# A change to a kernel

A Trainium2 kernel in Tile for eight cores. Each change is traced through the code before it is run; then its result is given, and at the end why.

## The inputs

From the reference program:

~~~python
kernel_name = 'mk_seq_preln_d2_jaxref_r8_d79041'
~~~

The reference program's inputs, by name, type and shape, before any split over the cores:

~~~text
L0_attn_x: bfloat16 [1, 2048, 128]
L0_attn_Wq: bfloat16 [128, 128]
L0_attn_Wk: bfloat16 [128, 128]
L0_attn_Wv: bfloat16 [128, 128]
L0_attn_Wo: bfloat16 [128, 128]
L0_ffn_router_w: bfloat16 [8, 128]
L0_ffn_gate_w: bfloat16 [8, 352, 128]
L0_ffn_up_w: bfloat16 [8, 352, 128]
L0_ffn_down_w: bfloat16 [8, 128, 352]
L1_attn_w_qkv: bfloat16 [128, 3072]
L1_attn_w_conv: bfloat16 [16, 1, 13, 1]
L1_attn_w_fc: bfloat16 [1024, 128]
L1_attn_b_fc: bfloat16 [128]
L1_ffn_gate_w: bfloat16 [8, 128]
L1_ffn_wg: bfloat16 [8, 64, 128]
L1_ffn_wu: bfloat16 [8, 64, 128]
L1_ffn_wd: bfloat16 [8, 128, 64]
L1_ffn_sg: bfloat16 [64, 128]
L1_ffn_su: bfloat16 [64, 128]
L1_ffn_sd: bfloat16 [128, 64]
~~~

## The kernel

This version passes the check below. Parts that the changes do not touch are left out, as marked.

~~~python
import numpy as np
import ml_dtypes
import concourse.bass as bass
from concourse import mybir
BF = mybir.dt.bfloat16
FH = mybir.dt.float16
F32 = mybir.dt.float32
ACT = mybir.ActivationFunctionType
ALU = mybir.AluOpType
AX = mybir.AxisListType
LNEXP = "natural_log_exp_and_others"
GROUPS = [list(range(8))]
CORES = ("core_a", "core_b", "hbm")
NEG = -30000.0
def input_shard_spec():
    return {
        "L0_ffn_gate_w": (CORES, None, None),
        "L0_ffn_up_w": (CORES, None, None),
        "L0_ffn_down_w": (CORES, None, None),
        "L1_attn_w_fc": (CORES, None),
        "L1_ffn_wg": (CORES, None, None),
        "L1_ffn_wu": (CORES, None, None),
        "L1_ffn_wd": (CORES, None, None),
    }
def _slopes():
    return np.power(2.0, -8.0 * np.linspace(0.0, 1.0, 16)).astype(np.float32)
def _tables():
# ... lines 28 to 31 left out
    kc[..., 5] = 1.0
    pos = (128 * np.arange(3)[None, :] + np.arange(128)[:, None] - 192).astype(np.float32)
    al = -pos[:, :, None] * sl[None, None, :]
    hi = al.astype(b).astype(np.float32)
    mid = (al - hi).astype(b).astype(np.float32)
    lo = (al - hi - mid).astype(b).astype(np.float32)
    kc[..., 1], kc[..., 2], kc[..., 3] = hi, mid, lo
    i = np.arange(128)
    a, j = i[:, None] % 32, np.arange(32)[None, :]
    msk = np.concatenate([np.where(j >= a, 0.0, NEG), np.where(j < a, 0.0, NEG)], axis=1)
    k, q = i[:, None], i[None, :]
    tri = np.concatenate([np.where(k >= q, 0.0, NEG), np.where(k < q, 0.0, NEG)], axis=1)
    win = np.concatenate([np.where(k >= q, 2.0, 0.0), np.where(k < q, 2.0, 0.0)], axis=1)
    cb = np.concatenate([kc.reshape(128, 384), msk, tri], axis=1)
    selm = np.zeros((128, 2, 16), np.float32)
    for r in range(6):
# ... lines 48 to 52 left out
    for p in range(8):
        vt[p, 64 * (p % 2) : 64 * (p % 2) + 64, 2] = 1.0
    vt[7, :, 1] = NEG
    rs = np.zeros((8, 16, 2, 128), np.float32)
    for p in range(8):
        for m in range(128):
            r, row = m // 16, m % 16
            if r == p - 1 and 6 <= row < 12:
                rs[p, row, 0, m] = 1.0
            if r == p + 1 and row < 6:
                rs[p, row, 1, m] = 1.0
    ch = np.concatenate([win, selm.reshape(128, 32)], axis=1)
    return cb, ch, vt, rs.reshape(8, 16, 256)
def kernel(tc, ins, outs):
    nc = tc.nc
    out = outs[0]
    V, S, G, T = nc.vector, nc.scalar, nc.gpsimd, nc.tensor
# ... lines 70 to 74 left out
    vpad = nc.dram_tensor("vpad_scratch", [2368], FH)
    ET = mybir.EngineType
    with tc.sbuf_pool(name="sb", bufs=1) as sb, tc.psum_pool(name="ps", bufs=1) as pp, tc.manual_schedule(
        engines={ET.PE, ET.Activation, ET.DVE, ET.Pool}
    ):
        def ps(shape, dt=F32, tag="ps", bufs=6, name="pst"):
            return pp.tile(shape, dt, tag=tag, bufs=bufs, name=name)
        def acc(shape, dt=F32, name="acc"):
            return pp.tile(shape, dt, tag="acc", bufs=2, name=name)
        def st(shape, dt, name):
            return sb.tile(shape, dt, name=name)
        def rt(shape, dt, tag, bufs):
            return sb.tile(shape, dt, name=tag, tag=tag, bufs=bufs)
        def mm(o, l, r, start=True, stop=True):
            T.matmul(o, lhsT=l, rhs=r, start=start, stop=stop, skip_group_check=True)
        pid = nc.sync.partition_id()
        x3 = st([128, 3, 128], BF, "x3")
        xin = ins["L0_attn_x"]
        wl0 = st([128, 4, 128], BF, "wl0")
        for i, n in enumerate(("Wq", "Wk", "Wv")):
            S.dma_start(out=wl0[:, i, :], in_=ins["L0_attn_" + n][:, :])
        cb = st([128, 704], BF, "cb")
        S.dma_start(out=cb[:], in_=cb_d[:, :])
        nc.sync.dma_start(out=x3[:, 0:2, :], in_=xin[0, bass.ds(pid * 256, 256), :].rearrange("(t p) c -> p t c", p=128))
        nc.sync.dma_start(out=x3[:, 2, :], in_=xin[0, bass.ds((pid * 256 + 256) % 2048, 128), :])
        kconst = cb[:, 0:384].rearrange("p (c h e) -> p c h e", c=3, h=16)
        msk64 = cb[:, 384:448].rearrange("p (a b) -> p a b", a=2)
# ... lines 102 to 114 left out
        vt = st([128, 3], F32, "vt")
        nc.sync.dma_start(out=vt[:], in_=vt_d[bass.ds(pid, 1), :, :].rearrange("o p t -> (o p) t"))
        nc.sync.dma_start(out=wl0[:, 3, :], in_=ins["L0_attn_Wo"][:, :])
        qkvw = st([128, 3, 128], BF, "qkvw")
        nc.sync.dma_start(
            out=qkvw[:],
            in_=ins["L1_attn_w_qkv"][:, :].rearrange("c (t n) -> c t n", t=3)[:, :, bass.ds(pid * 128, 128)],
        )
        wfc = st([128, 128], BF, "wfc")
# ... lines 124 to 136 left out
        rselh = st([16, 256], FH, "rselh")
        nc.sync.dma_start(out=rselh[:], in_=rs_d[bass.ds(pid, 1), :, :].rearrange("o p t -> (o p) t"))
        bfc = st([128, 128], BF, "bfc")
        nc.sync.dma_start(out=bfc[:], in_=ins["L1_attn_b_fc"][:].unsqueeze(0).broadcast_to((128, 128)))
        S.preload_act_table_set(LNEXP)
        identf = st([128, 128], F32, "identf")
        G.memset(identf[:], 1.0)
        G.affine_select(out=identf[:], in_=identf[:], pattern=[[1, 128]], compare_op=ALU.is_equal, fill=0.0, base=0, channel_multiplier=-1)
        ident = st([128, 128], BF, "ident")
        V.tensor_copy(ident[:], identf[:])
        zer = st([128, 512], BF, "zer")
        V.memset(zer[:], 0.0)
        cen_t = st([128, 128], BF, "cen")
        V.tensor_scalar(cen_t[:], identf[:], -1.0 / 128, None, op0=ALU.add)
        cen = cen_t[:]
        identh = st([128, 128], FH, "identh")
        V.tensor_copy(identh[:], identf[:])
        mT = st([128, 256], BF, "mT")
        V.memset(mT[:], 0.0)
# ... lines 156 to 160 left out
        qp = qk[:, :, 0:16, :]
        kp = qk[:, :, 16:32, :]
        V.memset(qk[:, 0:2, 0:16, 24:32], 0.0)
        V.memset(qk[:, 0:2, 0:16, 25:29], 1.0)
        vaug = st([128, 3, 16, 17], FH, "vaug")
        V.memset(vaug[:, :, :, 16:17], 1.0)
        ones32 = st([128, 64], F32, "ones32")
        V.memset(ones32[:], 1.0)
        i13 = st([64, 64], F32, "i13")
        V.tensor_scalar(i13[:], identf[0:64, 0:64], 3.25, None, op0=ALU.mult)
        blk4 = st([128, 4], F32, "blk4")
        for hh in range(4):
            G.memset(blk4[32 * hh : 32 * hh + 32, :], 0.0)
            G.memset(blk4[32 * hh : 32 * hh + 32, hh : hh + 1], 1.0)
        abd = st([64, 64], F32, "abd")
        V.memset(abd[:], 0.0)
        xna = st([128, 2, 132], FH, "xna")
        V.memset(xna[:, :, 128:132], 1.0)
        vz = st([1, 128], FH, "vz")
        V.memset(vz[:], 0.0)
# ... lines 181 to 185 left out
        for t in range(13):
            if t == 6:
                G.tensor_scalar(vph[:, t : t + 1], wcv[:, 12 - t : 13 - t], 1.0, None, op0=ALU.add)
            else:
                G.tensor_copy(vph[:, t : t + 1], wcv[:, 12 - t : 13 - t])
        nc.sync.dma_start(out=vpad[0:127].unsqueeze(0), in_=vz[0:1, 0:127])
        nc.sync.dma_start(out=vpad[127:2367].rearrange("(h n) -> h n", h=16), in_=vph[:, 0:140])
        band = st([128, 16, 140], FH, "band")
        vsrc = bass.AP(tensor=vpad[:].tensor, offset=0, ap=[[1, 128], [1, 2240]])
        nc.sync.dma_start(out=band[:].rearrange("p h n -> p (h n)"), in_=vsrc)
        jrev = st([128, 128], FH, "jrev")
        G.memset(jrev[:], 1.0)
        G.affine_select(out=jrev[:], in_=jrev[:], pattern=[[1, 128]], compare_op=ALU.is_equal, fill=0.0, base=-127, channel_multiplier=1)
# ... lines 199 to 201 left out
        G.affine_select(out=sel0[:], in_=sel0[:], pattern=[[1, 8], [0, 128]], compare_op=ALU.is_equal, fill=0.0, base=0, channel_multiplier=-1)
        wa = st([128, 8, 1088], BF, "wa")
        wb_own = st([128, 512], FH, "wb_own")
        wb = st([128, 8, 512], FH, "wb")
        wc_own = st([128, 256], BF, "wc_own")
        wc = st([128, 8, 256], BF, "wc")
        xe_own = st([128, 16], FH, "xe_own")
        xT = st([128, 8, 16], FH, "xT")
        a2a_own = st([64, 8, 130], F32, "a2a_own")
        a2a = st([64, 8, 130], F32, "a2a")
        g_own = st([128, 128], FH, "g_own")
        gall = st([128, 8, 128], FH, "gall")
        y_own = [st([128, 128], BF, f"y_own{c}") for c in range(2)]
        yall = [st([128, 8, 128], BF, f"yall{c}") for c in range(2)]
        with tc.collective(
            replica_groups=GROUPS,
            shared_outs=[wa[:], wb[:], wc[:], xT[:], a2a[:], gall[:], yall[0][:], yall[1][:]],
            sems=8,
        ) as cc:
            def allgather(k, dst, src):
                inc = cc.remote_dma_broadcast_einops(dst[:], src[:], remote_sem=cc.sems[k], repeat="R p f -> S p R f")
                cc.wait_inc(cc.sems[k], inc, acquire=[dst[:]])
            def run(tasks):
                for t in tasks:
                    t()
            def warm(n, t=None):
                w_ = ps([128, 512], name="warm") if t is None else t
                w2 = w_[:] if len(w_.shape) == 2 else w_[:].rearrange("p a b -> p (a b)")
                for _ in range(n):
                    mm(w2, ident[:, 0 : w_.shape[0]], zer[:, 0 : w2.shape[1]])
            qkvT = st([128, 3, 128], BF, "qkvT")
            fown = st([128, 2, 128], FH, "fown")
            shT = st([128, 2, 128], BF, "shT")
            rwT = st([128, 16], F32, "rwT")
            rwb = st([128, 16], BF, "rwb")
            wr0 = st([128, 8], F32, "wr0")
            xTf = st([128, 256], F32, "xTf")
            woT = st([128, 128], F32, "woT")
            th = st([128, 16, 12], FH, "th")
            bt = {}
            def b_gu_t(t, n):
                tp = ps([128, 352], BF, name="tp")
                for j in range(4):
                    T.transpose(tp[:, 88 * j : 88 * j + 88], t[:, j, :], ident[0:88, 0:88])
                bt[n] = tp
            def b_gu_c(n, o):
                S.copy(wa_own[:, o : o + 352], bt[n][:])
            def b_down_t():
                tp = ps([128, 3, 128], BF, name="tp")
                for j in range(3):
                    m = 96 if j == 2 else 128
                    T.transpose(tp[0:m, j, :], down_own[:, 128 * j : 128 * j + m], ident[:])
                bt["d"] = tp
            def b_down_c():
                tp = bt["d"]
                S.copy(wa_own[:, 704:960], tp[:, 0:2, :].rearrange("p a b -> p (a b)"))
                S.copy(wa_own[0:96, 960:1088], tp[0:96, 2, :])
                allgather(0, wa, wa_own)
            def b_qkvT():
                tp = ps([128, 4, 128], BF, name="tp")
                for i in range(3):
                    T.transpose(tp[:, i, :], qkvw[:, i, :], ident[:])
                T.transpose(tp[:, 3, :], wl0[:, 3, :], ident[:])
                S.copy(qkvT[:], tp[:, 0:3, :])
                S.copy(woT[:], tp[:, 3, :])
            def b_m():
                for hp in range(2):
                    m_ps = ps([128, 256], name="m_ps")
                    r = slice(64 * hp, 64 * hp + 64)
                    mm(m_ps[:, 0:128], qkvT[r, 0, :], qkvT[r, 1, :], start=True)
                    mm(m_ps[:, 128:256], qkvT[r, 1, :], qkvT[r, 0, :], start=False)
                    S.activation(wb_own[:, 256 * hp : 256 * hp + 256], m_ps[:], ACT.Copy, scale=0.125)
                allgather(1, wb, wb_own)
            def b_f():
                for hp in range(2):
                    f_ps = ps([128, 128], name="f_ps")
                    r = slice(64 * hp, 64 * hp + 64)
                    mm(f_ps[:], qkvT[r, 2, :], wfc[r, :])
                    S.copy(fown[:, hp, :], f_ps[:])
            def b_wc():
                tp = ps([128, 4, 128], BF, name="tp")
                T.transpose(tp[:, 0, :], f1w[:], ident[:])
                T.transpose(tp[:, 1, :], shw[:], ident[:])
                T.transpose(tp[0:64, 2, :], wds[:, 0, :], ident[:])
                T.transpose(tp[64:128, 2, :], wds[:, 0, :], ident[:])
                T.transpose(tp[0:64, 3, :], wds[:, 1, :], ident[:])
                f1T = st([128, 256], BF, "f1T")
                S.copy(f1T[:], tp[:, 0:2, :].rearrange("p a b -> p (a b)"))
                S.copy(wc_own[:, 128:256], tp[:, 2, :])
                S.copy(shT[0:64, 1, :], tp[0:64, 3, :])
                bt["f1T"] = f1T
            def b_wc2():
                f1T = bt["f1T"]
                c_ps = ps([128, 256], name="cen_ps")
                mm(c_ps[:], cen, f1T[:])
                S.copy(wc_own[:, 0:128], c_ps[:, 0:128])
                S.copy(shT[:, 0, :], c_ps[:, 128:256])
                allgather(2, wc, wc_own)
            def b_rw():
                tp = ps([128, 16], BF, name="tp")
                T.transpose(tp[:], rw[:], ident[0:16, 0:16])
                S.copy(rwb[:], tp[:])
            def b_rw2():
                c_ps = ps([128, 16], name="rw_ps")
                mm(c_ps[:], cen, rwb[:])
                S.copy(rwT[:], c_ps[:])
                o_ps = ps([128, 8], name="wr_ps")
                mm(o_ps[:], wof[:], rwT[:, 0:8])
                S.copy(wr0[:], o_ps[:])
                S.copy(xTf[:], xTb[:, 0:2, :].rearrange("p a b -> p (a b)"))
            def b_th():
                th_ps = ps([128, 16, 12], name="th_ps")
                mm(th_ps[:, :, 0:6], rselh[:, 0:128], band[0:16, :, 128:134])
                mm(th_ps[:, :, 6:12], rselh[:, 128:256], band[0:16, :, 122:128])
                S.copy(th[:], th_ps[:])
            def ln_stats(a, name):
                mv = st([128, 2], F32, name + "_mv")
                bs = st([128, 6], F32, name + "_bs")
                V.bn_stats(bs[:], a)
                V.bn_aggr(mv[:], bs[:])
                ve = st([128, 1], F32, name + "_ve")
                V.tensor_scalar(ve[:], mv[:, 1:2], 1e-5, None, op0=ALU.add)
                rstd = st([128, 1], F32, name + "_rstd")
                G.tensor_tensor(rstd[:], ve[:], mhalf[:], op=ALU.pow)
                return mv, rstd
            warm(6)
            G.tensor_copy(wof[:], wl0[:, 3, :])
            w_ps = ps([128, 384], BF, name="w_ps")
# ... lines 330 to 342 left out
            wcl = st([128, 384], BF, "wcl")
            V.tensor_tensor(wcl[:], wc_ps[:], wch[:], op=ALU.subtract)
            mv0 = st([128, 3, 2], F32, "mv0")
            for c in range(3):
# ... lines 347 to 349 left out
            thr = st([128, 3], F32, "thr")
            V.tensor_scalar(thr[:], mv0[:, :, 1], 1e-5, 1e-12, op0=ALU.add, op1=ALU.mult)
            V.tensor_scalar(qk[:, 2, 16:32, 28], qk[:, 2, 16:32, 24], vt[:, 1:2], None, op0=ALU.mult)
            r_pss = []
            for c in range(3):
# ... lines 355 to 363 left out
            def tr4(src, dst, eng):
                tp = ps([128, 4, 128], BF, name="tp")
                for g in range(4):
                    T.transpose(tp[:, g, :], src[:, 4 * g : 4 * g + 4, :], ident[:])
                (S.copy if eng is S else V.tensor_copy)(dst, tp[:])
# ... lines 369 to 404 left out
            mts = {}
            def max_mm(c, g2, hp):
                tiles = mts[c, g2, hp] = []
                for hh in (2 * hp, 2 * hp + 1):
# ... lines 409 to 412 left out
                for gi in range(2):
                    g = 2 * g2 + gi
                    for I in range(4):
                        for hh, s_ps in tiles:
# ... lines 417 to 421 left out
                            )
            def max_red(c, g2, hp):
                for hh, s_ps in mts[c, g2, hp]:
                    h0 = 8 * g2 + hh
                    V.tensor_reduce(nm[:, c, h0 : h0 + 5 : 4], s_ps[:], axis=AX.X, op=ALU.max, negate=True)
            def max_fin(c):
                V.tensor_copy(qp[:, c, :, 24], nm[:, c, :])
                V.tensor_tensor(qp[:, c, :, 29], nm[:, c, :], qp[:, c, :, 24], op=ALU.subtract)
            o_pss = [acc([128, 16, 17], name=f"o_ps{c}") for c in range(2)]
            pend = []
            def st_pair(c, g2, hp, engs=None):
                tiles = []
                late = g2 == 1 or hp == 1
# ... lines 435 to 462 left out
            def pv(n):
                for _ in range(n):
                    c, g2, hh, pT = pend.pop(0)
                    for gi in range(2):
                        h = 4 * (2 * g2 + gi) + hh
                        for seg in range(2):
                            mm(o_pss[c][:, h, :], pT[:, gi, seg, :], vaug[:, c + seg, h, :], start=c not in seen, stop=True)
                            seen.add(c)
# ... lines 471 to 576 left out
            def gmm(i):
                c, units, m = work[i]
                g_ps = ps([128, 4, 128], name="g_ps")
                for k, (e, j) in enumerate(units):
                    mm(g_ps[0:m, k, :], wa[:, e, 128 * j : 128 * j + m], xb[:, c, :], start=(k == 0))
                sg = rt([128, 4, 128], BF, "sg", 4)
                S.activation(sg[0:m], g_ps[0:m], ACT.Silu)
                gs[i] = sg
            def umm(i):
                c, units, m = work[i]
                u_ps = ps([128, 4, 128], name="u_ps")
                for k, (e, j) in enumerate(units):
                    mm(u_ps[0:m, k, :], wa[:, e, 352 + 128 * j : 352 + 128 * j + m], xm[:, c, e, :], start=(k == 0))
                hb = rt([128, 4, 128], BF, "hb", 5)
                V.tensor_tensor(hb[0:m], u_ps[0:m], gs[i][0:m], op=ALU.mult)
                hbs[i] = hb
            def down(i):
                c, units, m = work[i]
                if i % 6 == 0:
                    y_pss.append(acc([128, 128], name="y_ps"))
                for k, (e, j) in enumerate(units):
                    mm(
                        y_pss[c][:], hbs[i][0:m, k, :], wa[0:m, e, 704 + 128 * j : 832 + 128 * j],
                        start=(i % 6 == 0 and k == 0), stop=(i % 6 == 5 and k == 3),
                    )
            def xmask(c, e4):
                b_ps = ps([128, 4, 128], name="b_ps")
                for k in range(4):
                    mm(b_ps[:, k, :], sel0[:, 4 * e4 + k, :], mT[:, 128 * c : 128 * c + 128], start=(k == 0))
                S.copy(xmm[:, c, 4 * e4 : 4 * e4 + 4, :], b_ps[:])
            def xmul(c, e4):
                v_ = slice(4 * e4, 4 * e4 + 4)
                V.tensor_tensor(xm[:, c, v_, :], xmm[:, c, v_, :], xb[:, c, :].unsqueeze(1).broadcast_to((128, 4, 128)), op=ALU.mult)
# ... lines 610 to 642 left out
            def post2a(c):
                V.tensor_tensor(x2[:, c, :], y_pss[c][:], x1[:, c, :], op=ALU.add)
                sts.append(ln_stats(x2[:, c, :], f"l1{c}"))
            def post2b(c):
                mv, rstd = sts[c]
                V.tensor_scalar(xna[:, c, 0:128], x2[:, c, :], mv[:, 0:1], rstd[:], op0=ALU.subtract, op1=ALU.mult)
# ... lines 649 to 664 left out
            e_ps = ps([128, 16], name="e_ps")
            wt = acc([128, 512], name="wt")
            warm(6, wt)
            mm(e_ps[:], xna[:, 0, 0:128], selm[:, 0:16], start=True, stop=False)
            mm(e_ps[:], xna[:, 1, 0:128], selm[:, 16:32], start=False, stop=True)
            V.tensor_copy(xe_own[:], e_ps[:])
            allgather(3, xT, xe_own)
            G.tensor_tensor(x2b[:], x2[:], bfc[:].unsqueeze(1).broadcast_to((128, 2, 128)), op=ALU.add)
            xt_ps = ps([128, 2, 128], FH, name="xt_ps")
            xr_ps = ps([128, 2, 128], name="xr_ps")
            for c in range(2):
                T.transpose(xt_ps[:, c, :], xna[:, c, 0:128], identh[:])
                mm(xr_ps[:, c, :], xna[:, c, 0:128], jrev[:])
            S.copy(xnT[:], xt_ps[:].rearrange("p a b -> p (a b)"))
            S.copy(xrT[:], xr_ps[:])
            warm(4, wt)
            xl = xT[:, :, 12:16]
            ko_ps = ps([128, 2, 32], name="ko_ps")
            for hp in range(2):
                mm(ko_ps[:, hp, :], wb_own[:, 256 * hp + 128 : 256 * hp + 256], xl)
            xlc = st([128, 32], FH, "xlc")
            V.tensor_copy(xlc[:].rearrange("p (a b) -> p a b", a=8), xl)
            ko = st([128, 2, 32], FH, "ko")
            S.copy(ko[:], ko_ps[:])
            k_pss = [ps([128, 8, 32], name=f"k_ps{i}") for i in range(2)]
            q_ps = ps([128, 16, 32], name="q_ps")
            for h in range(16):
                b = 256 * (h % 2)
                mm(k_pss[h // 8][:, h % 8, :], wb[:, h // 2, b + 128 : b + 256], xl)
            KT = st([128, 16, 32], FH, "KT")
# ... lines 695 to 699 left out
            QT = st([128, 512], FH, "QT")
            S.copy(QT[:], q_ps[:].rearrange("p a b -> p (a b)"))
            KTf = KT[:].rearrange("p a b -> p (a b)")
            s2o = ps([64, 32], name="s2o")
            for hp in range(2):
                mm(s2o[32 * hp : 32 * hp + 32, :], xlc[:], ko[:, hp, :])
            s2 = ps([128, 4, 32], name="s2")
            for hh in range(4):
                mm(s2[32 * hh : 32 * hh + 32, :, :], xlc[:], KT[:].rearrange("p (g a) k -> p g a k", a=4)[:, :, hh, :])
            a1 = st([128, 3, 16, 32], FH, "a1")
            acT = st([128, 4, 256], FH, "acT")
            s1s, t1s, d1s = {}, {}, {}
            def s1_mm(c):
                s1 = ps([128, 16, 32], name="s1")
                lhs = xrT[:, c, :] if c < 2 else xT[:].rearrange("p a b -> p (a b)")
                mm(s1[:].rearrange("p a b -> p (a b)"), lhs, KTf)
                s1s[c] = s1
            def s1_max(c):
                m1 = st([128, 16], F32, f"m1_{c}")
                V.tensor_reduce(m1[:], s1s[c][:], axis=AX.X, op=ALU.max)
                d1s[c] = m1
            def s1_sub(c):
                t1 = st([128, 16, 32], F32, f"t1_{c}")
                V.tensor_tensor(t1[:], s1s[c][:], d1s[c][:].unsqueeze(2).broadcast_to((128, 16, 32)), op=ALU.subtract)
                t1s[c] = t1
            def s1_exp(c):
                S.activation(t1s[c][:], t1s[c][:], ACT.Exp)
            def s1_sum(c):
                d1_ = st([128, 16], F32, f"d1c_{c}")
                V.tensor_reduce(d1_[:], t1s[c][:], axis=AX.X, op=ALU.add)
                V.reciprocal(d1_[:], d1_[:])
                G.tensor_tensor(a1[:, c], t1s[c][:], d1_[:].unsqueeze(2).broadcast_to((128, 16, 32)), op=ALU.mult)
            nm3 = st([128, 4], F32, "nm3")
            p3 = st([128, 4, 256], FH, "p3")
            p3T = st([128, 2, 512], FH, "p3T")
            s3s = []
            def s3_mm():
                for g2 in range(2):
                    s3 = ps([128, 2, 256], name="s3")
                    for k in range(2):
                        g = 2 * g2 + k
                        mm(s3[:, k, :], QT[:, 128 * g : 128 * g + 128], xnT[:])
                    s3s.append(s3)
            def s3_max(g2):
                V.tensor_reduce(nm3[:, 2 * g2 : 2 * g2 + 2], s3s[g2][:], axis=AX.X, op=ALU.max, negate=True)
                for k in range(2):
                    g = 2 * g2 + k
                    S.activation(p3[:, g, :], s3s[g2][:, k, :], ACT.Exp, bias=nm3[:, g : g + 1])
            def s3_tr(c):
                tp = ps([128, 4, 128], FH, name="tp")
                for g in range(4):
                    T.transpose(tp[:, g, :], p3[:, g, 128 * c : 128 * c + 128], identh[:])
                S.copy(p3T[:, c, :], tp[:].rearrange("p a b -> p (a b)"))
            def s3_u(lo, hi):
                u3 = ps([64, 3, 130], name="u3")
                for s_ in range(lo, hi):
                    for c in range(2):
                        mm(u3[:, s_ - lo, 0:129], p3T[:, c, 64 * s_ : 64 * s_ + 64], xna[:, c, 0:129], start=(c == 0), stop=(c == 1))
                S.copy(a2a_own[:, lo:hi, 0:129], u3[:, 0 : hi - lo, 0:129])
            def s3_send():
                mm_ps = ps([64, 4, 2], name="mm_ps")
                mm(mm_ps[:, :, 0], identf[:, 0:64], nm3[:])
                mm(mm_ps[:, :, 1], identf[:, 64:128], nm3[:])
                V.tensor_copy(a2a_own[:, :, 129], mm_ps[:].rearrange("p a b -> p (a b)"))
                inc = cc.remote_dma_broadcast_einops(a2a[:], a2a_own[:], remote_sem=cc.sems[4], rearrange="R p S f -> S p R f")
                cc.wait_inc(cc.sems[4], inc, acquire=[a2a[:]])
            s3_mm()
            s1_mm(0)
            m2 = st([128, 4], F32, "m2")
            V.tensor_reduce(m2[:], s2[:], axis=AX.X, op=ALU.max)
            e2t = st([128, 4, 32], F32, "e2t")
            V.tensor_tensor(e2t[:], s2[:], m2[:].unsqueeze(2).broadcast_to((128, 4, 32)), op=ALU.subtract)
            S.activation(e2t[:], e2t[:], ACT.Exp)
            nmo = st([64, 1], F32, "nmo")
            V.tensor_reduce(nmo[:], s2o[:], axis=AX.X, op=ALU.max, negate=True)
            eo = st([64, 32], F32, "eo")
            so = st([64, 1], F32, "so")
            S.activation(eo[:], s2o[:], ACT.Exp, bias=nmo[:], accum_out=so[:])
            s3_max(0)
            sm2 = st([128, 4], F32, "sm2")
            V.tensor_reduce(sm2[:], e2t[:], axis=AX.X, op=ALU.add)
            V.reciprocal(sm2[:], sm2[:])
            V.tensor_tensor(e2t[:], e2t[:], sm2[:].unsqueeze(2).broadcast_to((128, 4, 32)), op=ALU.mult)
            warm(3, wt)
            cs_ps = ps([128, 4], name="cs_ps")
            mm(cs_ps[:], e2t[:].rearrange("p a b -> p (a b)"), blk4[:])
            ro = st([64, 1], F32, "ro")
            V.reciprocal(ro[:], so[:])
            for hp in range(2):
                r = slice(32 * hp, 32 * hp + 32)
                V.tensor_scalar(abd[r, r], eo[r, :], ro[r, 0:1], None, op0=ALU.mult)
            at_ps = ps([64, 64], name="at_ps")
            T.transpose(at_ps[:], abd[:], identf[0:64, 0:64])
            cm = st([128, 1], F32, "cm")
            V.tensor_reduce(cm[:], cs_ps[:], axis=AX.X, op=ALU.max)
            dg = st([128, 128], F32, "dg")
            V.tensor_scalar(dg[:], identf[:], cm[:], None, op0=ALU.mult)
            cb_ps = ps([64, 128], name="cb_ps")
            warm(3, wt)
            mm(cb_ps[:], ones32[:], dg[:])
            atb = st([64, 64], F32, "atb")
            S.copy(atb[:], at_ps[:])
            s3_max(1)
            y0_ps = ps([64, 64], name="y0_ps")
            mm(y0_ps[:], atb[:], atb[:])
            cmax = st([64, 1], F32, "cmax")
            V.tensor_reduce(cmax[:], cb_ps[:], axis=AX.X, op=ALU.max)
            cinv = st([64, 1], F32, "cinv")
            V.reciprocal(cinv[:], cmax[:])
            fin = {}
            def pinv():
                cols = 128
                X = st([64, 128], F32, "X0")
                V.tensor_scalar(X[:, 0:64], y0_ps[:], cinv[:, 0:1], -4.0, op0=ALU.mult, op1=ALU.mult)
                V.tensor_scalar(X[:, 64:128], abd[:], cinv[:, 0:1], None, op0=ALU.mult)
                for it in range(6):
                    lo = 64 if it == 5 else 0
                    q_ps = ps([64, 128], name="q_ps")
                    warm(1 if it else 3, wt)
                    mm(q_ps[:], X[:, 0:64], X[:])
                    W2 = st([64, 64], F32, f"W2_{it}")
                    V.tensor_scalar(W2[:], q_ps[:, 0:64], 1.0 / 256, None, op0=ALU.mult)
                    B = st([64, 128], F32, f"B_{it}")
                    V.scalar_tensor_tensor(B[:, lo:], in0=X[:, lo:], scalar=28.0, in1=q_ps[:, lo:], op0=ALU.mult, op1=ALU.add)
                    t_ps = ps([64, 128], name="t_ps")
                    warm(1, wt)
                    mm(t_ps[:, lo:], W2[:], B[:, lo:])
                    D = st([64, 128], F32, f"D_{it}")
                    V.scalar_tensor_tensor(D[:, lo:], in0=X[:, lo:], scalar=52.0 / 15, in1=q_ps[:, lo:], op0=ALU.mult, op1=ALU.add)
                    yield
                    Xn = st([64, 128], F32, f"X_{it + 1}")
                    V.scalar_tensor_tensor(Xn[:, lo:], in0=D[:, lo:], scalar=15.0 / 16, in1=t_ps[:, lo:], op0=ALU.mult, op1=ALU.add)
                    X = Xn
                    yield
                fin["Zt"] = X[:, 64:128]
            c_pss = []
            def conv_main(g2):
                c_ps = ps([128, 2, 256], name="c_ps")
                c_pss.append(c_ps)
                for gi in range(2):
                    for hh in range(4):
                        h = 4 * (2 * g2 + gi) + hh
                        o_ = c_ps[32 * hh : 32 * hh + 32, gi, :]
                        mm(o_[:, 0:134], a1[:, 0, h, :], band[:, h, 6:140], start=(gi == 0), stop=False)
                        mm(o_[:, 122:256], a1[:, 1, h, :], band[:, h, 0:134], start=False, stop=False)
            def conv_halo(g2):
                for gi in range(2):
                    for hh in range(4):
                        h = 4 * (2 * g2 + gi) + hh
                        o_ = c_pss[g2][32 * hh : 32 * hh + 32, gi, :]
                        mm(o_[:, 0:6], a1[:, 2, h, :], th[:, h, 0:6], start=False, stop=False)
                        mm(o_[:, 250:256], a1[:, 2, h, :], th[:, h, 6:12], start=False, stop=(gi == 1))
                S.copy(acT[:, 2 * g2 : 2 * g2 + 2, :], c_pss[g2][:])
            un = st([64, 128], F32, "un")
            wr = st([64, 8], F32, "wr")
            def comb_w():
                mx = st([64, 1], F32, "mx")
                V.tensor_reduce(mx[:], a2a[:, :, 129], axis=AX.X, op=ALU.min)
                S.activation(wr[:], a2a[:, :, 129], ACT.Exp, bias=mx[:], scale=-1.0)
            dw = st([64, 8, 64], F32, "dw")
            def comb_d():
                V.tensor_tensor(dw[:], identf[0:64, 0:64].unsqueeze(1).broadcast_to((64, 8, 64)), wr[:].unsqueeze(2).broadcast_to((64, 8, 64)), op=ALU.mult)
            def comb():
                uc = ps([64, 129], name="uc")
                for r_ in range(8):
                    mm(uc[:], dw[:, r_, :], a2a[:, r_, 0:129], start=(r_ == 0), stop=(r_ == 7))
                rl = st([64, 1], F32, "rl")
                V.reciprocal(rl[:], uc[:, 128:129])
                V.tensor_scalar(un[:], uc[:, 0:128], rl[:, 0:1], None, op0=ALU.mult)
            L = lambda f, *a: (lambda: f(*a))
            bg = [
                [L(s3_tr, 0), L(s3_tr, 1)],
                [L(s1_max, 0)],
                [L(s3_u, 0, 3), L(s1_mm, 1)],
                [L(s1_sub, 0), L(s3_u, 3, 6)],
                [L(s3_u, 6, 8), s3_send, L(s1_exp, 0)],
                [L(s1_max, 1)],
                [L(s1_mm, 2)],
                [L(s1_sub, 1), L(s1_exp, 1)],
                [L(s1_sum, 0)],
                [L(s1_max, 2)],
                [L(s1_sum, 1), comb_w, comb_d, comb],
            ]
            for k_, _ in enumerate(pinv()):
                if k_ < len(bg):
                    run(bg[k_])
            Zt = fin["Zt"]
            zu_ps = ps([128, 64], name="zu_ps")
            mm(zu_ps[:], un[:], Zt)
            zu = st([128, 64], FH, "zu")
            V.tensor_copy(zu[:], zu_ps[:])
            g_ps = ps([128, 128], name="g_ps2")
            for k in range(4):
                hp = k % 2
                mm(g_ps[32 * k : 32 * k + 32, :], zu[:, 32 * hp : 32 * hp + 32], fown[:, hp, :])
            V.tensor_scalar(g_own[:], g_ps[:], vt[:, 2:3], None, op0=ALU.mult)
            allgather(5, gall, g_own)
            s1_sub(2)
            s1_exp(2)
            S.preload_act_table(ACT.Silu)
            s1_sum(2)
            conv_main(0)
            conv_main(1)
            conv_halo(0)
            conv_halo(1)
            xx3 = st([128, 2, 128], F32, "xx3")
            xf3 = st([128, 2, 128], F32, "xf3")
            xb3 = st([128, 2, 128], BF, "xb3")
            xxT = acc([128, 256], name="xxT")
            for c in range(2):
                mm(xxT[:, 128 * c : 128 * c + 128], x2b[:, c, :], identf[:], start=(c == 0), stop=False)
            sts = []
            yas = []
            for c in range(2):
                ya_ps = ps([128, 128], name="ya_ps")
                for r_ in range(8):
                    mm(ya_ps[:], acT[:, r_ // 2, 128 * c : 128 * c + 128], gall[:, r_, :], start=(r_ == 0), stop=(r_ == 7))
                yas.append(ya_ps)
            for r_ in range(8):
                mm(xxT[:], gall[:, r_, :], acT[:, r_ // 2, :], start=False, stop=(r_ == 7))
            for c in range(2):
                V.tensor_tensor(xx3[:, c, :], yas[c][:], x2b[:, c, :], op=ALU.add)
                sts.append(ln_stats(xx3[:, c, :], f"ln4{c}"))
            V.tensor_copy(xb3[:], xxT[:].rearrange("p (a b) -> p a b", a=2))
            V.tensor_copy(xf3[:], xxT[:].rearrange("p (a b) -> p a b", a=2))
            l3_ps = ps([128, 2, 8], name="l3_ps")
            for c in range(2):
# ... lines 927 to 929 left out
            for c in range(2):
                g_ = ps([128, 8, 64], name="g_")
                mm(g_[:], xb3[:, c, :], wc[:, :, 0:64])
                gps.append(g_)
            for c in range(2):
                u_ = ps([128, 8, 64], name="u_")
                mm(u_[:], xb3[:, c, :], wc[:, :, 64:128])
                ups.append(u_)
                mm(sh_ps[:, c, :], xb3[:, c, :], shT[:, 0, :], start=(c == 0))
            lm3 = st([128, 2], F32, "lm3")
            V.tensor_reduce(lm3[:], l3_ps[:], axis=AX.X, op=ALU.max)
            dl = st([128, 2, 8], F32, "dl")
            V.tensor_tensor(dl[:], l3_ps[:], lm3[:].unsqueeze(2).broadcast_to((128, 2, 8)), op=ALU.subtract)
            hr = st([128, 2], F32, "hr")
            th3 = st([128, 2, 8], F32, "th3")
# ... lines 945 to 996 left out
~~~

## The check

Each version is built for the chip and then run in the instruction-level simulator with its race detector on. The run must end, and the outputs must be finite and agree with the reference within bounds. A version can fail by a data race, a semaphore race, a deadlock, NaN or inf, wrong values, a read of memory that it has not written, or a refusal by the build. The simulator fills memory that was never written with NaN and refuses most reads of bytes that still belong to an earlier tile. Tile gives a tile its slot at its first write; tiles of one tag take their slots in the order in which the code first writes them, while other ready work may be reordered; a deadlock over slots is found when the kernel is built.

## Change 1, to the kernel above

~~~diff
--- before.py
+++ after.py
@@ -56,10 +56,10 @@
     rs = np.zeros((8, 16, 2, 128), np.float32)
     for p in range(8):
         for m in range(128):
-            r, row = m // 16, m % 16
-            if r == p - 1 and 6 <= row < 12:
+            side, row = (m % 32) // 16, m % 16
+            if side == 0 and p > 0 and 6 <= row < 12:
                 rs[p, row, 0, m] = 1.0
-            if r == p + 1 and row < 6:
+            if side == 1 and p < 7 and row < 6:
                 rs[p, row, 1, m] = 1.0
     ch = np.concatenate([win, selm.reshape(128, 32)], axis=1)
     return cb, ch, vt, rs.reshape(8, 16, 256)
@@ -88,6 +88,7 @@
         def mm(o, l, r, start=True, stop=True):
             T.matmul(o, lhsT=l, rhs=r, start=start, stop=stop, skip_group_check=True)
         pid = nc.sync.partition_id()
+        pidg = G.partition_id()
         x3 = st([128, 3, 128], BF, "x3")
         xin = ins["L0_attn_x"]
         wl0 = st([128, 4, 128], BF, "wl0")
@@ -164,14 +165,8 @@
         V.memset(qk[:, 0:2, 0:16, 25:29], 1.0)
         vaug = st([128, 3, 16, 17], FH, "vaug")
         V.memset(vaug[:, :, :, 16:17], 1.0)
-        ones32 = st([128, 64], F32, "ones32")
-        V.memset(ones32[:], 1.0)
-        i13 = st([64, 64], F32, "i13")
-        V.tensor_scalar(i13[:], identf[0:64, 0:64], 3.25, None, op0=ALU.mult)
-        blk4 = st([128, 4], F32, "blk4")
-        for hh in range(4):
-            G.memset(blk4[32 * hh : 32 * hh + 32, :], 0.0)
-            G.memset(blk4[32 * hh : 32 * hh + 32, hh : hh + 1], 1.0)
+        onesh = st([128, 64], FH, "onesh")
+        V.memset(onesh[:], 1.0)
         abd = st([64, 64], F32, "abd")
         V.memset(abd[:], 0.0)
         xna = st([128, 2, 132], FH, "xna")
@@ -207,8 +202,9 @@
         wc = st([128, 8, 256], BF, "wc")
         xe_own = st([128, 16], FH, "xe_own")
         xT = st([128, 8, 16], FH, "xT")
-        a2a_own = st([64, 8, 130], F32, "a2a_own")
-        a2a = st([64, 8, 130], F32, "a2a")
+        a2a_own = st([64, 8, 66], F32, "a2a_own")
+        a2a = st([64, 8, 66], F32, "a2a")
+        a2a_oh, a2a_h = a2a_own[:].bitcast(FH), a2a[:].bitcast(FH)
         g_own = st([128, 128], FH, "g_own")
         gall = st([128, 8, 128], FH, "gall")
         y_own = [st([128, 128], BF, f"y_own{c}") for c in range(2)]
@@ -684,6 +680,9 @@
                 mm(ko_ps[:, hp, :], wb_own[:, 256 * hp + 128 : 256 * hp + 256], xl)
             xlc = st([128, 32], FH, "xlc")
             V.tensor_copy(xlc[:].rearrange("p (a b) -> p a b", a=8), xl)
+            xh = st([128, 2, 16], FH, "xh")
+            G.tensor_copy(xh[:, 0:1, :], xT[:, bass.ds((pidg + 7) % 8, 1), :])
+            G.tensor_copy(xh[:, 1:2, :], xT[:, bass.ds((pidg + 1) % 8, 1), :])
             ko = st([128, 2, 32], FH, "ko")
             S.copy(ko[:], ko_ps[:])
             k_pss = [ps([128, 8, 32], name=f"k_ps{i}") for i in range(2)]
@@ -706,13 +705,12 @@
             s2 = ps([128, 4, 32], name="s2")
             for hh in range(4):
                 mm(s2[32 * hh : 32 * hh + 32, :, :], xlc[:], KT[:].rearrange("p (g a) k -> p g a k", a=4)[:, :, hh, :])
-            a1 = st([128, 3, 16, 32], FH, "a1")
+            a1 = st([128, 2, 16, 32], FH, "a1")
             acT = st([128, 4, 256], FH, "acT")
             s1s, t1s, d1s = {}, {}, {}
             def s1_mm(c):
                 s1 = ps([128, 16, 32], name="s1")
-                lhs = xrT[:, c, :] if c < 2 else xT[:].rearrange("p a b -> p (a b)")
-                mm(s1[:].rearrange("p a b -> p (a b)"), lhs, KTf)
+                mm(s1[:].rearrange("p a b -> p (a b)"), xrT[:, c, :], KTf)
                 s1s[c] = s1
             def s1_max(c):
                 m1 = st([128, 16], F32, f"m1_{c}")
@@ -729,6 +727,23 @@
                 V.tensor_reduce(d1_[:], t1s[c][:], axis=AX.X, op=ALU.add)
                 V.reciprocal(d1_[:], d1_[:])
                 G.tensor_tensor(a1[:, c], t1s[c][:], d1_[:].unsqueeze(2).broadcast_to((128, 16, 32)), op=ALU.mult)
+            th1 = st([128, 4, 32], F32, "th1")
+            a1h = st([128, 4, 32], FH, "a1h")
+            def sh_mm():
+                s1 = ps([128, 4, 32], name="s1h")
+                for g in range(4):
+                    mm(s1[32 * g : 32 * g + 32].rearrange("p a b -> p (a b)"), xh[:].rearrange("p a b -> p (a b)"), KTf[:, 128 * g : 128 * g + 128])
+                s1s[2] = s1
+            def sh_max():
+                m1 = st([128, 4], F32, "m1_2")
+                V.tensor_reduce(m1[:], s1s[2][:], axis=AX.X, op=ALU.max)
+                V.tensor_tensor(th1[:], s1s[2][:], m1[:].unsqueeze(2).broadcast_to((128, 4, 32)), op=ALU.subtract)
+                S.activation(th1[:], th1[:], ACT.Exp)
+            def sh_sum():
+                d1_ = st([128, 4], F32, "d1c_2")
+                V.tensor_reduce(d1_[:], th1[:], axis=AX.X, op=ALU.add)
+                V.reciprocal(d1_[:], d1_[:])
+                G.tensor_tensor(a1h[:], th1[:], d1_[:].unsqueeze(2).broadcast_to((128, 4, 32)), op=ALU.mult)
             nm3 = st([128, 4], F32, "nm3")
             p3 = st([128, 4, 256], FH, "p3")
             p3T = st([128, 2, 512], FH, "p3T")
@@ -751,16 +766,17 @@
                     T.transpose(tp[:, g, :], p3[:, g, 128 * c : 128 * c + 128], identh[:])
                 S.copy(p3T[:, c, :], tp[:].rearrange("p a b -> p (a b)"))
             def s3_u(lo, hi):
-                u3 = ps([64, 3, 130], name="u3")
+                u3 = ps([64, 4, 130], name="u3")
                 for s_ in range(lo, hi):
                     for c in range(2):
-                        mm(u3[:, s_ - lo, 0:129], p3T[:, c, 64 * s_ : 64 * s_ + 64], xna[:, c, 0:129], start=(c == 0), stop=(c == 1))
-                S.copy(a2a_own[:, lo:hi, 0:129], u3[:, 0 : hi - lo, 0:129])
-            def s3_send():
+                        mm(u3[:, s_ - lo, :], p3T[:, c, 64 * s_ : 64 * s_ + 64], xna[:, c, 0:130], start=(c == 0), stop=(c == 1))
+                S.copy(a2a_oh[:, lo:hi, 0:130], u3[:, 0 : hi - lo, :])
+            def s3_mx():
                 mm_ps = ps([64, 4, 2], name="mm_ps")
                 mm(mm_ps[:, :, 0], identf[:, 0:64], nm3[:])
                 mm(mm_ps[:, :, 1], identf[:, 64:128], nm3[:])
-                V.tensor_copy(a2a_own[:, :, 129], mm_ps[:].rearrange("p a b -> p (a b)"))
+                S.copy(a2a_own[:, :, 65], mm_ps[:].rearrange("p a b -> p (a b)"))
+            def s3_send():
                 inc = cc.remote_dma_broadcast_einops(a2a[:], a2a_own[:], remote_sem=cc.sems[4], rearrange="R p S f -> S p R f")
                 cc.wait_inc(cc.sems[4], inc, acquire=[a2a[:]])
             s3_mm()
@@ -768,6 +784,7 @@
             m2 = st([128, 4], F32, "m2")
             V.tensor_reduce(m2[:], s2[:], axis=AX.X, op=ALU.max)
             e2t = st([128, 4, 32], F32, "e2t")
+            e2h = st([128, 4, 32], FH, "e2h")
             V.tensor_tensor(e2t[:], s2[:], m2[:].unsqueeze(2).broadcast_to((128, 4, 32)), op=ALU.subtract)
             S.activation(e2t[:], e2t[:], ACT.Exp)
             nmo = st([64, 1], F32, "nmo")
@@ -775,54 +792,45 @@
             eo = st([64, 32], F32, "eo")
             so = st([64, 1], F32, "so")
             S.activation(eo[:], s2o[:], ACT.Exp, bias=nmo[:], accum_out=so[:])
-            s3_max(0)
             sm2 = st([128, 4], F32, "sm2")
             V.tensor_reduce(sm2[:], e2t[:], axis=AX.X, op=ALU.add)
             V.reciprocal(sm2[:], sm2[:])
-            V.tensor_tensor(e2t[:], e2t[:], sm2[:].unsqueeze(2).broadcast_to((128, 4, 32)), op=ALU.mult)
-            warm(3, wt)
-            cs_ps = ps([128, 4], name="cs_ps")
-            mm(cs_ps[:], e2t[:].rearrange("p a b -> p (a b)"), blk4[:])
+            V.tensor_tensor(e2h[:], e2t[:], sm2[:].unsqueeze(2).broadcast_to((128, 4, 32)), op=ALU.mult)
             ro = st([64, 1], F32, "ro")
             V.reciprocal(ro[:], so[:])
+            cs_ps = ps([64, 4, 128], name="cs_ps")
+            for hh in range(4):
+                mm(cs_ps[:, hh, :], onesh[32 * hh : 32 * hh + 32, :], e2h[32 * hh : 32 * hh + 32].rearrange("p a b -> p (a b)"), start=True)
             for hp in range(2):
                 r = slice(32 * hp, 32 * hp + 32)
                 V.tensor_scalar(abd[r, r], eo[r, :], ro[r, 0:1], None, op0=ALU.mult)
             at_ps = ps([64, 64], name="at_ps")
             T.transpose(at_ps[:], abd[:], identf[0:64, 0:64])
-            cm = st([128, 1], F32, "cm")
-            V.tensor_reduce(cm[:], cs_ps[:], axis=AX.X, op=ALU.max)
-            dg = st([128, 128], F32, "dg")
-            V.tensor_scalar(dg[:], identf[:], cm[:], None, op0=ALU.mult)
-            cb_ps = ps([64, 128], name="cb_ps")
-            warm(3, wt)
-            mm(cb_ps[:], ones32[:], dg[:])
+            cmax = st([64, 1], F32, "cmax")
+            V.tensor_reduce(cmax[:], cs_ps[:], axis=AX.XY, op=ALU.max)
+            cinv = st([64, 1], F32, "cinv")
+            V.reciprocal(cinv[:], cmax[:])
             atb = st([64, 64], F32, "atb")
-            S.copy(atb[:], at_ps[:])
-            s3_max(1)
+            V.tensor_copy(atb[:], at_ps[:])
             y0_ps = ps([64, 64], name="y0_ps")
             mm(y0_ps[:], atb[:], atb[:])
-            cmax = st([64, 1], F32, "cmax")
-            V.tensor_reduce(cmax[:], cb_ps[:], axis=AX.X, op=ALU.max)
-            cinv = st([64, 1], F32, "cinv")
-            V.reciprocal(cinv[:], cmax[:])
+            s3_max(0)
+            s3_max(1)
             fin = {}
             def pinv():
-                cols = 128
                 X = st([64, 128], F32, "X0")
+                V.tensor_scalar(X[:, 64:128], abd[:], cinv[:, 0:1], None, op0=ALU.mult)
                 V.tensor_scalar(X[:, 0:64], y0_ps[:], cinv[:, 0:1], -4.0, op0=ALU.mult, op1=ALU.mult)
-                V.tensor_scalar(X[:, 64:128], abd[:], cinv[:, 0:1], None, op0=ALU.mult)
                 for it in range(6):
                     lo = 64 if it == 5 else 0
                     q_ps = ps([64, 128], name="q_ps")
-                    warm(1 if it else 3, wt)
                     mm(q_ps[:], X[:, 0:64], X[:])
+                    yield
                     W2 = st([64, 64], F32, f"W2_{it}")
                     V.tensor_scalar(W2[:], q_ps[:, 0:64], 1.0 / 256, None, op0=ALU.mult)
                     B = st([64, 128], F32, f"B_{it}")
                     V.scalar_tensor_tensor(B[:, lo:], in0=X[:, lo:], scalar=28.0, in1=q_ps[:, lo:], op0=ALU.mult, op1=ALU.add)
                     t_ps = ps([64, 128], name="t_ps")
-                    warm(1, wt)
                     mm(t_ps[:, lo:], W2[:], B[:, lo:])
                     D = st([64, 128], F32, f"D_{it}")
                     V.scalar_tensor_tensor(D[:, lo:], in0=X[:, lo:], scalar=52.0 / 15, in1=q_ps[:, lo:], op0=ALU.mult, op1=ALU.add)
@@ -847,45 +855,45 @@
                     for hh in range(4):
                         h = 4 * (2 * g2 + gi) + hh
                         o_ = c_pss[g2][32 * hh : 32 * hh + 32, gi, :]
-                        mm(o_[:, 0:6], a1[:, 2, h, :], th[:, h, 0:6], start=False, stop=False)
-                        mm(o_[:, 250:256], a1[:, 2, h, :], th[:, h, 6:12], start=False, stop=(gi == 1))
+                        r = slice(32 * (2 * g2 + gi), 32 * (2 * g2 + gi) + 32)
+                        T.matmul(o_[:, 0:6], lhsT=a1h[r, hh, :], rhs=th[r, h, 0:6], start=False, stop=False, skip_group_check=True, tile_position=(r.start, 32 * hh))
+                        T.matmul(o_[:, 250:256], lhsT=a1h[r, hh, :], rhs=th[r, h, 6:12], start=False, stop=(gi == 1), skip_group_check=True, tile_position=(r.start, 32 * hh))
                 S.copy(acT[:, 2 * g2 : 2 * g2 + 2, :], c_pss[g2][:])
             un = st([64, 128], F32, "un")
             wr = st([64, 8], F32, "wr")
+            dw = st([64, 8, 64], FH, "dw")
+            ucs = []
             def comb_w():
                 mx = st([64, 1], F32, "mx")
-                V.tensor_reduce(mx[:], a2a[:, :, 129], axis=AX.X, op=ALU.min)
-                S.activation(wr[:], a2a[:, :, 129], ACT.Exp, bias=mx[:], scale=-1.0)
-            dw = st([64, 8, 64], F32, "dw")
-            def comb_d():
-                V.tensor_tensor(dw[:], identf[0:64, 0:64].unsqueeze(1).broadcast_to((64, 8, 64)), wr[:].unsqueeze(2).broadcast_to((64, 8, 64)), op=ALU.mult)
-            def comb():
-                uc = ps([64, 129], name="uc")
-                for r_ in range(8):
-                    mm(uc[:], dw[:, r_, :], a2a[:, r_, 0:129], start=(r_ == 0), stop=(r_ == 7))
+                V.tensor_reduce(mx[:], a2a[:, :, 65], axis=AX.X, op=ALU.min)
+                S.activation(wr[:], a2a[:, :, 65], ACT.Exp, bias=mx[:], scale=-1.0)
+                G.tensor_tensor(dw[:], identf[0:64, 0:64].unsqueeze(1).broadcast_to((64, 8, 64)), wr[:].unsqueeze(2).broadcast_to((64, 8, 64)), op=ALU.mult)
+            def comb(lo, hi):
+                if lo == 0:
+                    ucs.append(ps([64, 129], name="uc"))
+                for r_ in range(lo, hi):
+                    mm(ucs[0][:], dw[:, r_, :], a2a_h[:, r_, 0:129], start=(r_ == 0), stop=(r_ == 7))
+            def comb_u():
                 rl = st([64, 1], F32, "rl")
-                V.reciprocal(rl[:], uc[:, 128:129])
-                V.tensor_scalar(un[:], uc[:, 0:128], rl[:, 0:1], None, op0=ALU.mult)
+                V.reciprocal(rl[:], ucs[0][:, 128:129])
+                V.tensor_scalar(un[:], ucs[0][:, 0:128], rl[:, 0:1], None, op0=ALU.mult)
             L = lambda f, *a: (lambda: f(*a))
             bg = [
-                [L(s3_tr, 0), L(s3_tr, 1)],
-                [L(s1_max, 0)],
-                [L(s3_u, 0, 3), L(s1_mm, 1)],
-                [L(s1_sub, 0), L(s3_u, 3, 6)],
-                [L(s3_u, 6, 8), s3_send, L(s1_exp, 0)],
-                [L(s1_max, 1)],
-                [L(s1_mm, 2)],
-                [L(s1_sub, 1), L(s1_exp, 1)],
-                [L(s1_sum, 0)],
-                [L(s1_max, 2)],
-                [L(s1_sum, 1), comb_w, comb_d, comb],
+                [L(s3_tr, 1)], [L(s3_u, 0, 3), s3_mx], [L(s1_max, 0)],
+                [L(s3_u, 3, 6)], [L(s3_u, 6, 8), s3_send], [L(s1_sub, 0), L(s1_exp, 0)],
+                [L(s1_mm, 1)], [sh_mm], [L(s1_max, 1)],
+                [], [], [L(s1_sub, 1), L(s1_exp, 1)],
+                [], [comb_w], [sh_max],
+                [L(comb, 0, 4)], [L(comb, 4, 8)], [],
             ]
+            s3_tr(0)
             for k_, _ in enumerate(pinv()):
-                if k_ < len(bg):
-                    run(bg[k_])
+                run(bg[k_])
+            comb_u()
             Zt = fin["Zt"]
             zu_ps = ps([128, 64], name="zu_ps")
             mm(zu_ps[:], un[:], Zt)
+            s1_sum(0)
             zu = st([128, 64], FH, "zu")
             V.tensor_copy(zu[:], zu_ps[:])
             g_ps = ps([128, 128], name="g_ps2")
@@ -894,10 +902,12 @@
                 mm(g_ps[32 * k : 32 * k + 32, :], zu[:, 32 * hp : 32 * hp + 32], fown[:, hp, :])
             V.tensor_scalar(g_own[:], g_ps[:], vt[:, 2:3], None, op0=ALU.mult)
             allgather(5, gall, g_own)
-            s1_sub(2)
-            s1_exp(2)
             S.preload_act_table(ACT.Silu)
-            s1_sum(2)
+            s1_sum(1)
+            sh_sum()
+            xxT = acc([128, 256], name="xxT")
+            for c in range(2):
+                mm(xxT[:, 128 * c : 128 * c + 128], x2b[:, c, :], identf[:], start=(c == 0), stop=False)
             conv_main(0)
             conv_main(1)
             conv_halo(0)
@@ -905,9 +915,6 @@
             xx3 = st([128, 2, 128], F32, "xx3")
             xf3 = st([128, 2, 128], F32, "xf3")
             xb3 = st([128, 2, 128], BF, "xb3")
-            xxT = acc([128, 256], name="xxT")
-            for c in range(2):
-                mm(xxT[:, 128 * c : 128 * c + 128], x2b[:, c, :], identf[:], start=(c == 0), stop=False)
             sts = []
             yas = []
             for c in range(2):
~~~

### Trace

**Step 1, hunks in order.**
1. `rs`: halo selection for partition m now goes by `side, row = (m % 32) // 16, m % 16`; shape is unchanged.
2. `pidg = G.partition_id()`: new core index on the Pool engine.
3. `ones32`, `i13`, `blk4` go; `onesh` [128,64] FH comes.
4. `a2a_own`, `a2a` shrink to [64,8,66] F32, with FH views `a2a_oh`, `a2a_h`.
5. `xh` [128,2,16] FH, copied from `xT` at dynamic indices.
6. `a1` loses chunk 2; `s1_mm` loses its third case.
7. `sh_mm`, `sh_max`, `sh_sum` with `th1`, `a1h`; PSUM tag `ps`.
8. `s3_u`: PSUM tile `u3` becomes [64,4,130], tag `ps`; the copy goes to the FH view. `s3_mx` is split from `s3_send`.
9. `e2h`, and a new `cs_ps` [64,4,128] in place of `cs_ps`, `dg` and `cb_ps`; warm-ups go; `s3_max` moves.
10. `pinv` gains a yield per iteration.
11. `conv_halo` uses 32-row tiles with `tile_position`; `comb` is split; `bg` has 18 entries.
12. Tail: `s1_sum`, `sh_sum` and `xxT` move.

**Step 2, halo selection (hunks 1, 5, 7).** For p=3, m=8: side 0, row 8, so `rs[3,8,0,8]=1`. For m=18: side 1, row 2, so `rs[3,2,1,18]=1`. For m=104: 104%32=8, side 0, row 8. Every group of 32 partitions thus repeats the same 32 halo rows. `xh[:,0]` is core p-1 and `xh[:,1]` is core p+1, so column 16·side+row of `xh` agrees with m%32. At p=0, (0+7)%8=7 reads a real core, and `p > 0` leaves the `th` row zero. Do `xh` reads precede the gather? `allgather(3, xT, xe_own)` acquires `xT[:]` earlier in the code, so the tracked read follows it. Pool reads and writes SBUF only here. Indices agree.

**Step 3, `sh_mm`.** For g=0 the output is partitions 0:32 and columns 0:128 of `KTf`, heads 0..3; for g=3 it is partitions 96:128 and heads 12..15. All four contract over 128 partitions and land in different quadrants. Each `start=True` clears only its own quadrant's bits. The tile is 4·32·4 = 512 bytes. `a1h[32g+m, hh, :]` is then head 4g+hh, which is what `conv_halo` takes with r=32(2·g2+gi). Mapping is sound.

**Step 4, payload of the exchange.** FH columns 0:130 occupy bytes 0..259 of each 264-byte row. F32 column 65 occupies bytes 260..263. Together they cover all 264 bytes, so nothing unwritten is sent. `xna[:, c, 0:130]` reads columns 128 and 129, set by `V.memset(xna[:, :, 128:132], 1.0)`. `comb` takes FH 0:129, and `comb_w` takes F32 column 65. Layout closes on byte arithmetic.

**Step 5, size of `u3`.** The line is `u3 = ps([64, 4, 130], name="u3")`, and `ps` has `dt=F32, tag="ps", bufs=6`. Before: 3·130·4 = 1560 bytes per partition. After: 4·130·4 = 2080 bytes. The Trainium skill's PSUM page gives a bank as 2 KiB per partition and 8 banks, 16 KiB in all. 2080 exceeds 2048 by 32 bytes.

Question: does the extra size reach the allocation although only three of the four rows are ever used? The loop runs (0,3), (3,6), (6,8), so `s_ - lo` is at most 2 and the matmuls end at byte 3·520 = 1560. The allocation, however, goes by the declared shape. Tiles of one tag share `bufs` slots, sized to the largest tile of the tag, and PSUM slots are padded to whole banks. So a `ps` slot grows from one bank to two.

Total: `ps` is 6·2 = 12 banks, 24576 bytes. `acc` has `bufs=2`, and its largest printed tile is `wt` [128,512] F32, 2048 bytes, so 2 banks. Together 14 banks, 28672 bytes, against 8 banks, 16384 bytes. Even without rounding, 6·2080 + 2·2048 = 16576 bytes, which is 192 over.

Could the earlier version already have had a larger `ps` tile, so that the pool fits some other way? 6 + 2 = 8 banks leaves no spare, and the other printed tiles are at most 2048 bytes: `warm` 512·4, `s1` 16·32·4, `s3` 2·256·4, `g_ps` 4·128·4. The diff lowers neither `bufs=6` nor `bufs=2`. No dtype is passed to `u3`, so F32 holds. The pool no longer fits.

**Step 6, `cs_ps`.** [64,4,128] F32 is exactly 2048 bytes, one bank. The four matmuls read `onesh[32*hh : 32*hh+32]`, so they come from row tiles 0, 32, 64 and 96, and all write partitions 0..63 of the same bank. The columns are disjoint, so `start=True` on each does no harm to values already written. The engines' concurrency is another matter: the Trainium skill's PSUM page says different row tiles may not access one bank at the same time and that nothing in hardware orders them. Tile adds only queue order between two TensorE instructions. No wait on another engine stands between these four. This is a bank conflict, second in line.

**Step 7, `conv_halo`.** For g2=0: gi=0 uses row tile 0 and gi=1 row tile 32; for hh=0 both write partitions 0..31 of `c_pss[0]`, one bank. Four matmuls, hh=0..3 of gi=0, precede the first of gi=1, and only queue order holds them. The same class of hazard as step 6.

**Step 8, the remainder.** `pinv` now yields three times in each of 6 iterations, 18 in all, and `bg` has 18 entries, so `run(bg[k_])` stays in range. `s1_max(0)` runs at index 2 after the `s1_mm(0)` before the loop; `sh_mm` at 7 precedes `sh_max` at 14; `comb_w` at 13 follows `s3_send` at 4; `comb` at 15 and 16 precedes `comb_u`. `s1_sum(1)` follows `s1_exp(1)` at 11. `i13` has no printed reader, and `ones32` and `blk4` lose theirs with the removed lines. `cmax` reduces `cs_ps` over XY, giving the largest column sum over 4·128 columns, as the removed chain did. No name is read before it is made.

**Step 9, weighing.** Steps 6 and 7 need a run to show a conflict. Step 5 comes while memory is being laid out, and it does not depend on any schedule: a 2080-byte slot six times over beside two full banks cannot be placed in 16 KiB. The forecast is that the build will refuse the kernel for lack of PSUM space, before any instruction is simulated.

Verdict before the run: the build refuses it (chance of passing: 3 in 100).

### Result

The version was refused by the build.

~~~text
ValueError: Not enough space for pool "ps" with 28 kb per partition, max_allocated=0 in MemoryType.PSUM. There was 8 banks left
Pool allocated at kernel.py:90
~~~

## Trying a fix

Step 5 found it: `u3` at 2080 bytes makes each `ps` slot two banks, so 12 + 2 = 14 banks, the message's 28 kb, against its 8 left. Three rows suffice. Steps 6 and 7 hold too, so those row-tile matmuls become full-row with zeroed blocks.

~~~diff
--- before.py
+++ after.py
@@ -166,6 +166,8 @@
         vaug = st([128, 3, 16, 17], FH, "vaug")
         V.memset(vaug[:, :, :, 16:17], 1.0)
-        onesh = st([128, 64], FH, "onesh")
-        V.memset(onesh[:], 1.0)
+        onesh = st([128, 4, 64], FH, "onesh")
+        V.memset(onesh[:], 0.0)
+        for hh in range(4):
+            V.memset(onesh[32 * hh : 32 * hh + 32, hh, :], 1.0)
         abd = st([64, 64], F32, "abd")
         V.memset(abd[:], 0.0)
@@ -235,4 +237,5 @@
             woT = st([128, 128], F32, "woT")
             th = st([128, 16, 12], FH, "th")
+            V.memset(th[:], 0.0)
             bt = {}
             def b_gu_t(t, n):
@@ -310,5 +313,6 @@
                 mm(th_ps[:, :, 0:6], rselh[:, 0:128], band[0:16, :, 128:134])
                 mm(th_ps[:, :, 6:12], rselh[:, 128:256], band[0:16, :, 122:128])
-                S.copy(th[:], th_ps[:])
+                for g in range(4):
+                    S.copy(th[32 * g : 32 * g + 32, 4 * g : 4 * g + 4, :], th_ps[32 * g : 32 * g + 32, 4 * g : 4 * g + 4, :])
             def ln_stats(a, name):
                 mv = st([128, 2], F32, name + "_mv")
@@ -767,5 +771,5 @@
                 S.copy(p3T[:, c, :], tp[:].rearrange("p a b -> p (a b)"))
             def s3_u(lo, hi):
-                u3 = ps([64, 4, 130], name="u3")
+                u3 = ps([64, 3, 130], name="u3")
                 for s_ in range(lo, hi):
                     for c in range(2):
@@ -801,5 +805,5 @@
             cs_ps = ps([64, 4, 128], name="cs_ps")
             for hh in range(4):
-                mm(cs_ps[:, hh, :], onesh[32 * hh : 32 * hh + 32, :], e2h[32 * hh : 32 * hh + 32].rearrange("p a b -> p (a b)"), start=True)
+                mm(cs_ps[:, hh, :], onesh[:, hh, :], e2h[:].rearrange("p a b -> p (a b)"), start=True)
             for hp in range(2):
                 r = slice(32 * hp, 32 * hp + 32)
@@ -856,7 +860,6 @@
                         h = 4 * (2 * g2 + gi) + hh
                         o_ = c_pss[g2][32 * hh : 32 * hh + 32, gi, :]
-                        r = slice(32 * (2 * g2 + gi), 32 * (2 * g2 + gi) + 32)
-                        T.matmul(o_[:, 0:6], lhsT=a1h[r, hh, :], rhs=th[r, h, 0:6], start=False, stop=False, skip_group_check=True, tile_position=(r.start, 32 * hh))
-                        T.matmul(o_[:, 250:256], lhsT=a1h[r, hh, :], rhs=th[r, h, 6:12], start=False, stop=(gi == 1), skip_group_check=True, tile_position=(r.start, 32 * hh))
+                        mm(o_[:, 0:6], a1h[:, hh, :], th[:, h, 0:6], start=False, stop=False)
+                        mm(o_[:, 250:256], a1h[:, hh, :], th[:, h, 6:12], start=False, stop=(gi == 1))
                 S.copy(acT[:, 2 * g2 : 2 * g2 + 2, :], c_pss[g2][:])
             un = st([64, 128], F32, "un")
~~~

`u3` takes 1560 bytes, so `ps` and `acc` fit in 6 + 2 = 8 banks. The zero blocks in `onesh` and `th` leave every sum as it was, and at `cs_ps` and in `conv_halo` no bank receives writes from two row tiles. `onesh` adds 384 bytes per partition, less than the exchange buffers gave back. Open risks are the dynamic Pool copies into `xh`, the FH views and slot order among six `ps` slots, none of which has been run; passing is likelier than not. Chance of passing: 77 in 100.

The patched version passed the check.

The run confirms that the build places the pool and that the whole version passes; it was not run on a chip. The patch cures the refusal. It gives up the 32-row tiles of `cs_ps` and `conv_halo`, with any overlap between them. No run tested those hunks alone, so it is not shown that the check needed them. The forecast's "no bank receives writes from two row tiles" speaks of `cs_ps` and `conv_halo` alone, not of the left-out lines.

## Why change 1 failed

The rule is the builder's: slots of one tag take the size of its largest tile, and PSUM slots are padded to whole banks. The bank size comes from the Trainium skill's PSUM page. Before the change, the three rows of `u3` kept it inside one bank, so the six `ps` slots and two `acc` slots filled PSUM exactly.

On a chip. The build refuses this version, so no program exists and nothing reaches a chip.

The trace in hindsight. Step 5 decided it, and the refusal bears out its rounding to banks.

Step 7 is false in one count: "Four matmuls, hh=0..3 of gi=0, precede the first of gi=1". Each `hh` issues two `T.matmul` calls, so eight precede it.

The hazard named in steps 6 and 7, different row tiles writing one bank, was not run by itself. The patched version does not have it at those two places: `onesh[:, hh, :]` with `e2h[:]`, and `a1h[:, hh, :]` with `th[:, h, 0:6]`, contract over all 128 partitions, and `tile_position` is gone.

To carry over. When a change adds or enlarges a PSUM tile, multiply out the bytes per partition of the largest tile of its tag, round them up to whole banks of 2048 bytes, multiply by the buffers of the tag, and add the other tags of the pool. The sum must fit in the banks left to the pool, here all 8, if no tile is placed with `offset=`.
